# A change to a kernel

A Trainium2 kernel in raw Bass. Each change is traced through the code before it is run; then its result is given, and at the end why.

## The inputs

The reference program's inputs, by name, type and shape:

~~~text
L0_attn_x: float32 [4, 1024, 128]
L0_attn_W_in: float32 [128, 512]
L0_attn_conv_w: float32 [256, 4]
L0_attn_conv_b: float32 [256]
L0_attn_W_xproj: float32 [256, 40]
L0_attn_W_dt: float32 [8, 256]
L0_attn_b_dt: float32 [256]
L0_attn_A_log: float32 [256, 16]
L0_attn_D: float32 [256]
L0_attn_W_out: float32 [256, 128]
L0_ffn_wg: float32 [128, 8]
L0_ffn_w1: float32 [8, 128, 512]
L0_ffn_b1: float32 [8, 512]
L0_ffn_w2: float32 [8, 512, 128]
L0_ffn_b2: float32 [8, 128]
L1_attn_Wq: float32 [128, 128]
L1_attn_Wk: float32 [128, 128]
L1_attn_Wv: float32 [128, 128]
L1_attn_Wo: float32 [128, 128]
L1_attn_Wf1: float32 [128, 8]
L1_attn_Wf2: float32 [8, 128]
L1_attn_Wg1: float32 [128, 8]
L1_attn_Wg2: float32 [8, 128]
L1_attn_norm_weight: float32 [128]
L1_ffn_phi_w: float32 [2048, 128]
L1_ffn_phi_b: float32 [2048]
L1_ffn_expert_w: float32 [64, 128, 128]
L1_ffn_expert_b: float32 [64, 128]
~~~

## The kernel

This version passes the check below. Parts that the changes do not touch are left out, as marked.

~~~python
from contextlib import ExitStack
import numpy as np
import concourse.bass as bass
from concourse import mybir
F32 = mybir.dt.float32
BF16 = mybir.dt.bfloat16
U32 = mybir.dt.uint32
ALU = mybir.AluOpType
ACT = mybir.ActivationFunctionType
AX = mybir.AxisListType.X
P = 128
CHUNK = 512
EPS = 1e-5
LOWEST = -3.0e38
BATCH, TIME, D = 4, 1024, 128
TOKENS = BATCH * TIME
TILES = TOKENS // P
PER_BATCH = TIME // P
HALVES = TIME // CHUNK
CHUNKS = TOKENS // CHUNK
PER_CHUNK = CHUNK // P
E, K, H = 8, 2, 512
HB = H // P
CAP = K * (TOKENS // E)
SLOTS = E * CAP
ROW = D + 1
EC = CAP // CHUNK
FAR = float(1 << 20)
DI, DS, DCONV, RANK = 256, 16, 4, 8
DT = DI // P
CONV_PAD = DCONV - 1
HEADS, HD = 16, 8
NEXP, PSLOT = 64, 32
SOFT = NEXP * PSLOT
ST = SOFT // P
EPT = P // PSLOT
NH = NEXP // 2
UNITS = 2 * TILES
RING = 4
HW = SOFT // 2
GROUP = 4
PUT = 8
ENGINES = 5
KEPT = (0, 2, 3, 5)
GROUPS = BATCH * DT
SCANS = GROUPS * DS
NW = 6
NB = 4
def build(nc, a, out, disp, ytok, bvals):
    with ExitStack() as ctx:
        def sb(name, shape, dt=F32):
            return ctx.enter_context(nc.sbuf_tensor(name, shape, dt))
        sems = {}
        def sem(name):
            if name not in sems:
                sems[name] = ctx.enter_context(nc.semaphore(name))
            return sems[name]
        def ds(start, size):
            return bass.ds(start, size)
        def repeat(eng, n, body):
            body(0, True)
            with eng.Fori(1, n) as i:
                body(i, False)
        X = sb("X", [P, TILES, D])
        XN = sb("XN", [P, TILES, ROW])
        XT = sb("XT", [P, BATCH, CONV_PAD + TIME])
        ps = ctx.enter_context(nc.psum_tensor("ps", [P, 8, CHUNK], F32))
        loads = [[], []]
        def resident(name, shape, src, dt=F32):
            t = sb("c_" + name, shape, dt)
            full = t[tuple(slice(None) for _ in shape)]
            loads[name not in ("ident", "rev", "wg", "row_id")].append((full, src))
            return t
# ... lines 74 to 117 left out
        ARENA = 120 * 256
        arena = sb("arena", [P, ARENA])
        class Cut:
            def __init__(self):
                self.at = 0
# ... lines 123 to 198 left out
        NKV = 4
# ... lines 200 to 219 left out
        cut.at = NEXP * D
        Lc = cut([RING, HW])
        xts = cut([2, P])
        xns = cut([2, P])
# ... lines 224 to 226 left out
        Dd = cut([RING, HW])
        mD = cut([RING, NH])
        sD = cut([RING, NH])
        rD = cut([RING, NH])
        mxC = cut([2, TILES, PSLOT])
        mCs = cut([TILES, 2 * PSLOT], BF16)
        flat = arena[:, 0:NEXP * D]
        t8 = flat[:, 0:4096].rearrange("p (a b) -> p a b", b=CHUNK)
# ... lines 235 to 238 left out
        def pbank(i, n=1):
            return ps[:, i, :] if n == 1 else ps[:, i:i + n, :].rearrange("p a b -> p (a b)")
        def over(t, n):
            return t.unsqueeze(2).to_broadcast([t.shape[0], t.shape[1], n])
        def below(i, n):
            return isinstance(i, int) and i < n
        def dispatch_loop(eng, units):
            units(0)
            units(1)
            with eng.Fori(2, UNITS // RING - 1) as i:
                units(i)
            units(UNITS // RING - 1)
        def stage_end(eng, k):
            eng.drain().then_inc(sem("stage"), 1)
            eng.wait_ge(sem("stage"), ENGINES * (k + 1))
        def hold(eng, s, value):
            eng.wait_ge(s, value)
            if not isinstance(value, int):
                eng.nop(nofuse=True)
        def tap(d, h, j):
            return u_pad[:, d, CHUNK * h + j:CHUNK * (h + 1) + j]
        class Chain:
            def __init__(self, eng, name):
                self.eng, self.sem, self.n = eng, sem(name), 0
            def __call__(self, ins):
                self.n += 1
                ins.then_inc(self.sem, 1)
                self.eng.wait_ge(self.sem, self.n)
        def unit(g):
            return g // (DT * DS), g // DS % DT, g % DS
        block = ctx.enter_context(nc.Block())
        @block.sync
        def _(sp_):
# ... lines 272 to 276 left out
            def clear(m):
                for t, name in ((disp[m], "disp_zero"), (ytok[m], "ytok_zero")):
                    width = t.shape[1]
                    sp_.dma_start(t.rearrange("(p a) d -> p a d", p=P),
                                  zero[:, 0:width].unsqueeze(1).to_broadcast([P, SLOTS // P, width])).then_inc(sem(name), 16)
# ... lines 282 to 288 left out
                def weights(e, b):
                    sp_.dma_start(w1s[:, b, :], a["L0_ffn_w1"][ds(e, 1), :, :].rearrange("a d h -> (a d) h"))\
                        .then_inc(sem(f"w_in{b}"), 16)
                    sp_.dma_start(w2s[:, b, :, :], a["L0_ffn_w2"][ds(e, 1), :, :].rearrange("a (k p) d -> p (a k) d", p=P))\
                        .then_inc(sem(f"w_in{b}"), 16)
# ... lines 294 to 297 left out
                def pair(i, first, last=False):
                    for p in range(2):
                        for c in range(EC):
                            if not (first and p == 0):
                                sp_.wait_ge(sem("d_T"), 16 * m + 4 * i + 2 * p + c - 1)
                                sp_.wait_ge(sem("y_at"), 16 * m + 4 * i + 2 * p + c - 1)
                            sp_.dma_start(dtile[:, c, :, :], dsp[:, ds(4 * i + 2 * p + c, 1), :, :].rearrange("p a j d -> p (a j) d"))\
                                .then_inc(sem(f"d_in{c}"), 16)
                        if not (first and p == 0) and not (last and p == 1):
                            sp_.wait_ge(sem("l2"), 16 * m + 4 * i + 2 * p)
                            weights(2 * i + p + 1, 1 - p)
# ... lines 309 to 335 left out
            def soft(k, last=False):
                sp_.dma_start(We, a["L1_ffn_expert_w"].rearrange("n d h -> d n h")).then_inc(sem("we"), 16)
                ebs = a["L1_ffn_expert_b"].rearrange("(s j) h -> j s h", j=EPT)
                for j in range(EPT):
                    sp_.dma_start(eb[PSLOT * j:PSLOT * (j + 1), :, :], ebs[j].partition_broadcast(PSLOT))\
                        .then_inc(sem("we"), 16)
                if not last:
                    stage_end(sp_, k + 1)
# ... lines 344 to 353 left out
        def _(pool):
# ... lines 355 to 371 left out
                def store(i, first):
                    for c in range(EC):
                        hold(pool, sem("y_out"), 16 * m + EC * i + c + 1)
                        for j in range(PER_CHUNK):
                            pool.indirect_dma_start(
                                ytok[m], bass.IndirectOffsetOnAxis(ap=y_at[:, PER_CHUNK * c + j:PER_CHUNK * c + j + 1], axis=0),
                                yo[:, c, j, :], None, bounds_check=K * TOKENS - 1, oob_is_err=False)\
                                .then_inc(sem(f"y_put{c}"), 16)
# ... lines 380 to 392 left out
            def input_term(g):
                b, d, n = unit(g)
                hold(pool, sem("dtu"), g // DS + 1)
                hold(pool, sem(f"row_in{g % NB}"), 16 * (g // NB + 2))
                if g >= NW:
                    hold(pool, sem("ysum"), g + 1 - NW)
                pool.tensor_tensor(w[g % NW], dtu[:, g // DS % 2, :], Bs[:, g % NB, :], ALU.mult).then_inc(sem("dBu"), 1)
            def output_term(g):
                hold(pool, sem("scan"), g + 1)
                hold(pool, sem("Cs"), g // 2 + 1)
                pool.tensor_tensor(w[g % NW], w[g % NW], Cs[:, g // 2 % 2, :], ALU.mult).then_inc(sem("hC_odd"), 1)
# ... lines 404 to 414 left out
            def soft(s, k):
                base = UNITS * s
                def normalise(u, r):
                    hold(pool, sem("rD"), u + 1)
                    if not below(u, RING):
                        hold(pool, sem("slotX"), u + 1 - RING)
                    pool.tensor_tensor(Dd[:, r, :].rearrange("p (n q) -> p n q", q=PSLOT),
                                       Ed[:, r, :].rearrange("p (n q) -> p n q", q=PSLOT),
                                       over(rD[:, r, :], PSLOT), ALU.mult).then_inc(sem("Dd"), 1)
                def shift(u, r):
                    hold(pool, sem("mD"), u + 1)
                    if not below(u, RING):
                        hold(pool, sem("Dd"), u + 1 - RING)
                    pool.tensor_tensor(Ed[:, r, :].rearrange("p (n q) -> p n q", q=PSLOT),
                                       Lc[:, r, :].rearrange("p (n q) -> p n q", q=PSLOT),
                                       over(mD[:, r, :], PSLOT), ALU.subtract).then_inc(sem("Es"), 1)
                def units(i):
                    for r in range(RING):
                        u = base + RING * i + r
                        shift(u, r)
                        if not below(RING * i + r, 2):
                            normalise(u - 2, (r - 2) % RING)
                dispatch_loop(pool, units)
                for r in (2, 3):
                    normalise(base + UNITS - RING + r, r)
                if s == 0:
                    stage_end(pool, k + 1)
            soft(0, 3)
            def gla(b, first):
                for v in range(HD):
                    hold(pool, sem("kv_scan"), HD * b + v + 1)
                    pool.tensor_tensor(kv[:, v % NKV, :], q_s[:, ds(b, 1), :].rearrange("p a t -> p (a t)"), kv[:, v % NKV, :],
                                       ALU.mult).then_inc(sem("qS"), 1)
# ... lines 448 to 451 left out
        def _(act):
            chain = Chain(act, "act_chain")
            act.preload_act_table_set("natural_log_exp_and_others")
            def ln_scale(n, c):
                hold(act, sem("ln_var"), 8 * n + c + 1)
                act.activation(ln_s[:, 6, ds(4 * c, 4)], ln_s[:, 5, ds(4 * c, 4)], ACT.Ln).then_inc(sem("ln_ln"), 1)
                hold(act, sem("ln_ln"), 8 * n + c + 1)
                act.activation(ln_s[:, 7, ds(4 * c, 4)], ln_s[:, 6, ds(4 * c, 4)], ACT.Exp, scale=-0.5)\
                    .then_inc(sem("ln_rstd"), 1)
            def ln_copies(n, b, h, bank):
                c = 2 * b + h
                if n in KEPT:
                    hold(act, sem("ln_x"), 8 * n + c + 1)
                    act.activation(XN[:, ds(4 * c, 4), 0:D], stage[:, h, :].rearrange("p (j d) -> p j d", d=D),
                                   ACT.Copy).then_inc(sem("ln_keep"), 1)
                hold(act, sem("ln_T"), 8 * n + c + 1)
                act.activation(XT[:, ds(b, 1), CONV_PAD + CHUNK * h:CONV_PAD + CHUNK * (h + 1)].rearrange("p a t -> p (a t)"),
                               pbank(bank), ACT.Copy).then_inc(sem("ln_XT"), 1)
# ... lines 470 to 482 left out
                def evac_T(v, c):
                    hold(act, sem("d_T"), v + 1)
                    act.activation(dT[:, c, :], pbank(c), ACT.Copy).then_inc(sem("dT"), 1)
                base = 16 * m
                evac_T(base, 0)
                def chunks(i, first, last=False):
                    for p in range(2):
                        for c in range(EC):
                            v = base + 4 * i + 2 * p + c
                            for hb in (0, 2):
                                hold(act, sem("l1"), HB * v + hb + 1)
                                act.activation(hT[:, c, hb, :], pbank(2 + hb), ACT.Relu,
                                               bias=b1[:, ds(2 * i + p, 1), hb:hb + 1].rearrange("p a b -> p (a b)"))\
                                    .then_inc(sem("hT_act"), 1)
                            if not (last and p == 1 and c == EC - 1):
                                evac_T(v + 1, 1 - c)
# ... lines 499 to 535 left out
            def low_rank(v, b, h):
                hold(act, sem("bc_ps"), v + 1)
                act.activation(BCs[0:96, ds(b * TIME + CHUNK * h, CHUNK)], pbank(6 + h)[0:96, :], ACT.Copy).then_inc(sem("dts"), 1)
                act.activation(dts[0:RANK, ds(b, 1), CHUNK * h:CHUNK * (h + 1)].rearrange("p a t -> p (a t)"),
                               pbank(6 + h)[96:96 + RANK, :], ACT.Copy).then_inc(sem("dts"), 1)
                act.activation(Bf[:, ds(b * TIME + CHUNK * h, CHUNK)], pbank(6 + h)[0:DS, :], ACT.Copy).then_inc(sem("dts"), 1)
# ... lines 542 to 545 left out
            def magnitude(v, h, d):
                hold(act, sem("x_ps"), DT * v + d + 1)
                act.activation(sp_ln[:, h, d, :], pbank(DT * h + d), ACT.Abs, bias=b_dt[:, d:d + 1]).then_inc(sem("sp1"), 1)
            def softplus(b, first, last=False):
                for h in range(HALVES):
                    v = 2 * b + h
                    hold(act, sem("sp1"), DT * v + 2)
                    act.activation(sp_ln[:, h, :, :], sp_ln[:, h, :, :], ACT.Exp, scale=-1.0).then_inc(sem("sp2"), 1)
                    if not (last and h == 1):
                        if not (first and h == 0):
                            hold(act, sem("delta"), DT * v)
                        for d in range(DT):
                            magnitude(v + 1, 1 - h, d)
                    hold(act, sem("sp2"), v + 1)
                    act.activation(sp_ln[:, h, :, :], sp_ln[:, h, :, :], ACT.Ln, bias=1.0).then_inc(sem("sp3"), 1)
            hold(act, sem("BCs"), CHUNKS)
            for d in range(DT):
                magnitude(0, 0, d)
            softplus(0, True)
            with act.Fori(1, BATCH - 1) as i:
                softplus(i, False)
            softplus(BATCH - 1, False, True)
            hold(act, sem("pre_all"), 1)
            def decay(g):
                b, d, n = unit(g)
                if g >= 2:
                    hold(act, sem("scan"), g - 1)
                act.activation(pbank(2 + 2 * (g % 2), 2), dlt[d][:, TIME * b:TIME * (b + 1)], ACT.Exp, scale=A_neg[:, d, n:n + 1])\
                    .then_inc(sem("dA"), 1)
            def output_gate(g):
                hold(act, sem("bc"), g)
                if g // 2 >= 2:
                    hold(act, sem("hC_odd"), g // 2 - 1)
                act.activation(Cs[:, g // 2 % 2, :], pbank(0, 2), ACT.Copy).then_inc(sem("Cs"), 1)
            decay(0)
            decay(1)
            for g in range(0, SCANS, 2):
                output_gate(g + 1)
                if g + 2 < SCANS:
                    decay(g + 2)
                    decay(g + 3)
            for c in range(CHUNKS):
                ln_scale(2, c)
                if c:
                    ln_copies(2, (c - 1) // 2, (c - 1) % 2, 6)
            ln_copies(2, BATCH - 1, 1, 6)
            stage_end(act, 2)
            experts(1, 2)
            def soft(s, k):
                base = UNITS * s
                def copy_xt(t, r):
                    if not below(t, 2):
                        hold(act, sem("L"), base + 2 * t - 2)
                    act.activation(xts[:, r, :], XT[:, ds(t // PER_BATCH, 1), ds(CONV_PAD + (P * t) % TIME, P)]
                                   .rearrange("p a t -> p (a t)"), ACT.Copy).then_inc(sem("xts"), 1)
                def copy_xn(t, r):
                    if not below(t, 2):
                        hold(act, sem("slotX"), base + 2 * t - 2)
                    act.activation(xns[:, r, :], XN[:, ds(t, 1), 0:D].rearrange("p a d -> p (a d)"),
                                   ACT.Copy).then_inc(sem("xns"), 1)
                def copy_L(u, r):
                    hold(act, sem("L"), base + u + 1)
                    if not below(u, RING):
                        hold(act, sem("Es"), base + u + 1 - RING)
                        hold(act, sem("mxC"), base + u + 1 - RING)
                    act.activation(Lc[:, r, :], pbank(2 * (r % 2), 2), ACT.Copy).then_inc(sem("Lc"), 1)
                def units(i):
                    last = isinstance(i, int) and i == UNITS // RING - 1
                    for r in range(RING):
                        u = RING * i + r
                        if not (last and r == RING - 1):
                            copy_L(u + 1, (r + 1) % RING)
                        if r % 2 == 0:
                            if not last:
                                copy_xt(2 * i + 2 + r // 2, r // 2)
                            if not below(u, 1):
                                copy_xn(2 * i - 1 + r // 2, 1 - r // 2)
                        hold(act, sem("Es"), base + u + 1)
                        act.activation(Ed[:, r, :], Ed[:, r, :], ACT.Exp).then_inc(sem("Ed"), 1)
                copy_xt(0, 0)
                copy_xt(1, 1)
                copy_L(0, 0)
                dispatch_loop(act, units)
                copy_xn(TILES - 1, 1)
                for g in range(4):
                    hold(act, sem("mCT_ps"), 4 * s + g + 1)
                    act.activation(mCT[0:64, 1024 * g:1024 * (g + 1)], pbank(4 + g).bitcast(BF16)[0:64, :], ACT.Copy)\
                        .then_inc(sem("mCT"), 1)
                    if g % 2 == 1:
                        h = g // 2
                        hold(act, sem("slot_c"), 2 * s + h + 1)
                        act.activation(slotB[:, 1024 * h:1024 * (h + 1)], slotA[:, 1024 * h:1024 * (h + 1)], ACT.Square)\
                            .then_inc(sem("slot_sq"), 1)
                for h in range(2):
                    hold(act, sem("slot_v"), 2 * s + h + 1)
                    chain(act.activation(slotB[:, 1024 * h:1024 * (h + 1)], pbank(4 + 2 * h, 2), ACT.Ln, bias=eps[:, :]))
                    act.activation(slotB[:, 1024 * h:1024 * (h + 1)], slotB[:, 1024 * h:1024 * (h + 1)], ACT.Exp,
                                   scale=-0.5).then_inc(sem("slot_r"), 1)
                def slots_tanh():
                    for h in range(2):
                        hold(act, sem("slot_n"), 2 * s + h + 1)
                        act.activation(slotA[:, 1024 * h:1024 * (h + 1)], slotA[:, 1024 * h:1024 * (h + 1)], ACT.Tanh)\
                            .then_inc(sem("slot_t"), 1)
                    act.preload_act_table_set("natural_log_exp_and_others")
                def exp_T(v, c, first, before=None, beside=None, at=0):
                    for t in range(ST):
                        if beside and t == at:
                            beside()
                        if before and t == ST - 4:
                            ln_scale(4, 2 * before[0] + before[1])
                        hold(act, sem("LT"), ST * v + t + 1)
                        if t == 0 and not first:
                            hold(act, sem("yT_ps"), v - 1)
                        act.activation(Ec[c][:, t, :], pbank(t % 4), ACT.Exp, bias=phi_bc[:, t:t + 1])\
                            .then_inc(sem("Ec"), 1)
                def finish(v):
                    hold(act, sem("Z"), v + 1)
                    act.activation(lnz, pbank(4), ACT.Ln).then_inc(sem("lnz"), 1)
                    hold(act, sem("lnz"), v + 1)
                    act.activation(Rz, lnz, ACT.Exp, scale=-1.0).then_inc(sem("Rz"), 1)
                def copy_y(v):
                    hold(act, sem("yT_ps"), v + 1)
                    act.activation(yT, pbank(5), ACT.Copy).then_inc(sem("yT"), 1)
                base = CHUNKS * s
                exp_T(base, 0, True, beside=slots_tanh, at=12)
                hold(act, sem("Yt"), 4 * (s + 1))
                exp_T(base + 1, 1, True, beside=lambda: finish(base), at=9)
                copy_y(base)
                finish(base + 1)
# ... lines 675 to 730 left out
        def _(dve):
# ... lines 732 to 752 left out
            def ln_apply(n, c, h):
                v = 8 * n + c
                dve.wait_ge(sem("ln_rstd"), v + 1)
                if not (isinstance(v, int) and v < 2):
                    dve.wait_ge(sem("ln_T"), v - 1)
                    if n in KEPT and not (isinstance(c, int) and c < 2):
                        dve.wait_ge(sem("ln_keep"), 8 * KEPT.index(n) + c - 1)
                for j in range(PER_CHUNK):
                    t = 4 * c + j
                    ins = dve.tensor_scalar(stage[:, h, D * j:D * (j + 1)], X[:, ds(t, 1), :].rearrange("p a d -> p (a d)"),
                                            ln_s[:, 8, ds(t, 1)], ln_s[:, 7, ds(t, 1)], ALU.subtract, ALU.mult)
                ins.then_inc(sem("ln_x"), 1)
# ... lines 765 to 798 left out
            def experts(m, k):
# ... lines 800 to 807 left out
                for q, top in enumerate((m1, m2)):
                    src = lg if q == 0 else g8[2]
                    mq = mask[:, q, :].rearrange("p (t e) -> p t e", e=E)
                    chain(dve.tensor_reduce(top, src, AX, ALU.max))
                    chain(dve.tensor_tensor(g8[0], src, over(top, E), ALU.is_equal))
                    chain(dve.tensor_tensor(g8[1], g8[0], revb, ALU.mult))
                    chain(dve.tensor_reduce(rank[:, q, :], g8[1], AX, ALU.max))
                    chain(dve.tensor_tensor(mq, g8[1], over(rank[:, q, :], E), ALU.is_equal))
                    dve.nop().then_inc(sem("masks"), 1)
# ... lines 817 to 830 left out
                    chain(dve.tensor_tensor(tmp[:, at], loc[:, at], mask[:, q, :], ALU.mult))
                    chain(dve.tensor_reduce(place[:, q, :], tmp[:, at].rearrange("p (t e) -> p t e", e=E), AX, ALU.add))
                    dve.tensor_scalar(ok[:, q, :], place[:, q, :], CAP + 0.5, None, ALU.is_lt)
                    dve.tensor_scalar(lc[:, q, :], place[:, q, :], float(CAP), -1.0, ALU.min, ALU.add)
# ... lines 835 to 853 left out
                def places(v, c, loaded, used):
                    rows = dtile[:, c, :, D]
                    dve.wait_ge(sem(f"d_in{c}"), 16 * loaded)
                    if not below(v, 1):
                        dve.wait_ge(sem("y_at"), v)
                    if not below(used, 1):
                        dve.wait_ge(sem(f"y_put{c}"), 16 * PER_CHUNK * used)
                    dve.tensor_scalar(empty, rows, 0.5, FAR, ALU.is_lt, ALU.mult).then_inc(sem("empty"), 1)
                    dve.wait_ge(sem("empty"), v + 1)
                    dve.scalar_tensor_tensor(y_at[:, PER_CHUNK * c:PER_CHUNK * (c + 1)], rows, -1.0, empty, ALU.add, ALU.add)\
                        .then_inc(sem("y_at"), 1)
                def chunks(i, first):
                    for p in range(2):
                        for c in range(EC):
                            r = 4 * i + 2 * p + c
                            v = sbase + r
                            for hb in (1, 3):
                                dve.wait_ge(sem("l1"), HB * v + hb + 1)
                                dve.tensor_scalar(hT[:, c, hb, :], pbank(2 + hb),
                                                  b1[:, ds(2 * i + p, 1), hb:hb + 1].rearrange("p a b -> p (a b)"), 0.0,
                                                  ALU.add, ALU.max).then_inc(sem("hT_dve"), 1)
                            places(v, c, 8 * m + 2 * i + p + 1, 8 * m + 2 * i + p)
                            if not (first and p == 0 and c == 0):
                                e = 2 * i + p if c == 1 else 2 * i + p - 1
                                add_bias(v - 1, 1 - c, e, 8 * m + 2 * i + p if c == 1 else 8 * m + 2 * i + p - 1)
                def add_bias(v, c, e, stored):
                    dve.wait_ge(sem("l2"), v + 1)
                    if not below(stored, 1):
                        dve.wait_ge(sem(f"y_put{c}"), 16 * PER_CHUNK * stored)
                    dve.tensor_tensor(yo[:, c, :, :], pbank(6 + c).rearrange("p (j d) -> p j d", d=D),
                                      b2[:, ds(e, 1), :].to_broadcast([P, PER_CHUNK, D]), ALU.add).then_inc(sem("y_out"), 1)
# ... lines 885 to 898 left out
            def split_bc(v, b, h):
                S = BCs[:, ds(b * TIME + CHUNK * h, CHUNK)]
                dve.wait_ge(sem("dts"), 3 * (v + 1))
                if not below(v, 1):
                    dve.wait_ge(sem("BCs"), v)
                dve.tensor_tensor(bcf[0:96, :], pbank(6 + h)[0:96, :], S[0:96, :], ALU.subtract).then_inc(sem("bc_rest"), 1)
                dve.wait_ge(sem("bc_rest"), v + 1)
                dve.tensor_copy(bcm[64:96, :], bcf[64:96, :]).then_inc(sem("bc_mid"), 1)
                dve.tensor_copy(S[32:64, :], bcf[32:64, :])
                dve.wait_ge(sem("bc_mid"), v + 1)
                dve.tensor_tensor(S[64:96, :], bcf[64:96, :], bcm[64:96, :], ALU.subtract).then_inc(sem("BCs"), 1)
            def project(b, first):
                for h in range(HALVES):
                    v = 2 * b + h
                    for j in range(1, DCONV):
                        for d in range(DT):
                            dve.wait_ge(sem(f"tap{d}"), 3 * v + j)
                            dve.scalar_tensor_tensor(cacc[:, d, :], tap(d, h, j), conv_w[:, d, j:j + 1], cacc[:, d, :],
                                                     ALU.mult, ALU.add).then_inc(sem(f"conv{d}" if j == DCONV - 1 else f"tap{d}"), 1)
                    if not (first and h == 0):
                        split_bc(v - 1, b if h else b - 1, 1 - h)
            repeat(dve, BATCH, project)
            split_bc(CHUNKS - 1, BATCH - 1, 1)
            def deltas(b, first):
                for h in range(HALVES):
                    v = 2 * b + h
                    for d in range(DT):
                        dve.wait_ge(sem("sp1"), DT * v + d + 1)
                        dve.tensor_scalar(sp_relu[:, h, d, :], pbank(DT * h + d), b_dt[:, d:d + 1], 0.0, ALU.add, ALU.max)\
                            .then_inc(sem("relu"), 1)
                    dve.wait_ge(sem("relu"), DT * (v + 1))
                    dve.wait_ge(sem("sp3"), v + 1)
                    for d in range(DT):
                        dve.tensor_tensor(dlt[d][:, ds(b * TIME + CHUNK * h, CHUNK)], sp_relu[:, h, d, :], sp_ln[:, h, d, :],
                                          ALU.add).then_inc(sem("delta"), 1)
            dve.wait_ge(sem("stored"), 16 * CHUNKS)
            repeat(dve, BATCH, deltas)
            dve.wait_ge(sem("delta"), DT * CHUNKS)
            dve.wait_ge(sem("BCs"), CHUNKS)
            dve.wait_ge(sem("uc"), DT * CHUNKS)
            dve.wait_ge(sem("x_ps"), DT * CHUNKS)
            dve.nop().then_inc(sem("pre_all"), 1)
            def steps_times_u(q):
                b, d = q // DT, q % DT
                if q >= 2:
                    dve.wait_ge(sem("dBu"), DS * (q - 1))
                dve.tensor_tensor(dtu[:, q % 2, :], dlt[d][:, TIME * b:TIME * (b + 1)], uc[:, d, b, :], ALU.mult)\
                    .then_inc(sem("dtu"), 1)
            def scan(g):
                dve.wait_ge(sem("dA"), g + 1)
                dve.wait_ge(sem("dBu"), g + 1)
                dve.tensor_tensor_scan(w[g % NW], pbank(2 + 2 * (g % 2), 2), w[g % NW], 0.0, ALU.mult, ALU.add)\
                    .then_inc(sem("scan"), 1)
            def output_term(g):
                dve.wait_ge(sem("scan"), g + 1)
                dve.wait_ge(sem("bc"), g + 2)
                dve.tensor_tensor(w[g % NW], w[g % NW], pbank(0, 2), ALU.mult).then_inc(sem("hC_even"), 1)
            def gated(q):
                b, d = q // DT, q % DT
                dve.wait_ge(sem("ysum"), DS * (q + 1))
                dve.tensor_tensor(uc[:, d, b, :], pbank(6, 2), zs[:, d, b, :], ALU.mult).then_inc(sem("yz"), 1)
            dve.wait_ge(sem("zs"), DT * CHUNKS)
            steps_times_u(0)
            steps_times_u(1)
            for g in range(0, SCANS, 2):
                q = g // DS
                scan(g)
                scan(g + 1)
                output_term(g)
                if q and g % DS == 0:
                    gated(q - 1)
                if q and g % DS == 4 and q + 1 < GROUPS:
                    steps_times_u(q + 1)
            gated(GROUPS - 1)
            for c in range(CHUNKS):
                dve.wait_ge(sem("m_out"), c + 1)
                xb = X[:, 4 * c:4 * (c + 1), :]
                chain(dve.tensor_tensor(xb, xb, pbank(c % 4).rearrange("p (j d) -> p j d", d=D), ALU.add))
                dve.nop().then_inc(sem("m_add"), 1)
                ln_statistics(2, c)
                if c:
                    ln_apply(2, c - 1, (c - 1) % 2)
            ln_apply(2, CHUNKS - 1, 1)
            stage_end(dve, 2)
            experts(1, 2)
            def soft(s, k):
                base = UNITS * s
                def maxima(u, t, r):
                    dve.wait_ge(sem("Lc"), u + 1)
                    if not below(u, RING):
                        dve.wait_ge(sem("Es"), u + 1 - RING)
                    dve.tensor_reduce(mD[:, r, :], Lc[:, r, :].rearrange("p (n q) -> p n q", q=PSLOT), AX, ALU.max)\
                        .then_inc(sem("mD"), 1)
                    dve.tensor_reduce(mxC[:, r % 2, ds(t, 1), :].rearrange("p a q -> p (a q)"),
                                      Lc[:, r, :].rearrange("p (n q) -> p q n", q=PSLOT), AX, ALU.max).then_inc(sem("mxC"), 1)
                def sums(u, r):
                    dve.wait_ge(sem("Ed"), u + 1)
                    dve.tensor_reduce(sD[:, r, :], Ed[:, r, :].rearrange("p (n q) -> p n q", q=PSLOT), AX, ALU.add)\
                        .then_inc(sem("sD"), 1)
                    dve.wait_ge(sem("sD"), u + 1)
                    dve.reciprocal(rD[:, r, :], sD[:, r, :]).then_inc(sem("rD"), 1)
                def units(i):
                    for r in range(RING):
                        u = base + RING * i + r
                        maxima(u, 2 * i + r // 2, r)
                        if not below(RING * i + r, 1):
                            sums(u - 1, (r - 1) % RING)
                dispatch_loop(dve, units)
                sums(base + UNITS - 1, RING - 1)
                dve.wait_ge(sem("slotX"), UNITS * (s + 1))
                for h in range(2):
                    dve.tensor_scalar(slotX[:, HW * h:HW * (h + 1)], pbank(4 + 2 * h, 2), -33000.0, 65000.0,
                                      ALU.max, ALU.min).then_inc(sem("clipped"), 1)
                chain(dve.memset(mCT[64:P, :], 0.0))
                dve.wait_ge(sem("mxC"), UNITS * (s + 1))
                chain(dve.tensor_tensor(mxC[:, 0, :, :], mxC[:, 0, :, :], mxC[:, 1, :, :], ALU.max))
                chain(dve.tensor_scalar(mCs[:, :, 0:PSLOT], mxC[:, 0, :, :], -1.0, None, ALU.mult))
                dve.scalar_tensor_tensor(mCs[:, :, PSLOT:2 * PSLOT], mxC[:, 0, :, :], -1.0, mCs[:, :, 0:PSLOT],
                                         ALU.mult, ALU.subtract).then_inc(sem("mCs"), 1)
                for h in range(2):
                    dve.wait_ge(sem("slot_m"), 2 * s + h + 1)
                    dve.tensor_tensor(slotA[:, 1024 * h:1024 * (h + 1)], slotX[:, 1024 * h:1024 * (h + 1)], pbank(2 * h, 2),
                                      ALU.subtract).then_inc(sem("slot_c"), 1)
                for h in range(2):
                    dve.wait_ge(sem("slot_r"), 2 * s + h + 1)
                    dve.tensor_tensor(slotA[:, 1024 * h:1024 * (h + 1)], slotA[:, 1024 * h:1024 * (h + 1)],
                                      slotB[:, 1024 * h:1024 * (h + 1)], ALU.mult).then_inc(sem("slot_n"), 1)
                for g in range(4):
                    dve.wait_ge(sem("Yt_ps"), 4 * s + g + 1)
                    if g == 0:
                        dve.wait_ge(sem("we"), 16 * (1 + EPT) * (s + 1))
                    dve.tensor_tensor(Yt[:, 4 * g:4 * (g + 1), :], pbank(4 + g).rearrange("p (s h) -> p s h", h=D),
                                      eb[:, 4 * g:4 * (g + 1), :], ALU.add).then_inc(sem("Yt"), 1)
                base = CHUNKS * s
                def normalise(v, c):
                    ec = Ec[c]
                    for j, (dst, lo, hi) in enumerate(((t8[:, 0:4, :], ec[:, 0:4, :], ec[:, 4:8, :]),
                                                       (t8[:, 4:8, :], ec[:, 8:12, :], ec[:, 12:16, :]),
                                                       (t4, t8[:, 0:4, :], t8[:, 4:8, :]),
                                                       (t2, t4[:, 0:2, :], t4[:, 2:4, :]), (t1, t2[:, 0, :], t2[:, 1, :]))):
                        if j < 2:
                            dve.wait_ge(sem("Ec"), ST * v + 8 * (j + 1))
                        else:
                            dve.wait_ge(sem("tree"), 5 * v + j)
                        dve.tensor_tensor(dst, lo, hi, ALU.add).then_inc(sem("tree"), 1)
                    dve.wait_ge(sem("Rz"), v + 1)
                    for g in range(2):
                        half = ec[:, 8 * g:8 * (g + 1), :]
                        dve.tensor_tensor(half, half, Rz.unsqueeze(1).to_broadcast([P, ST // 2, CHUNK]), ALU.mult)\
                            .then_inc(sem("C"), 1)
                def residual(v, i2, c):
                    dve.wait_ge(sem("y_tok"), v + 1)
                    xb = X[:, ds(8 * i2 + 4 * c, 4), :]
                    dve.scalar_tensor_tensor(xb, pbank(6).rearrange("p (j d) -> p j d", d=D), 0.5, xb, ALU.mult, ALU.add)\
                        .then_inc(sem("s_add"), 1)
                    if s == 0:
                        dve.wait_ge(sem("s_add"), v + 1)
                        ln_statistics(4, 2 * i2 + c)
                normalise(base, 0)
# ... lines 1058 to 1080 left out
            def gla_in(b, first):
                for h in range(HALVES):
                    v = 2 * b + h
                    for j, (t, c) in enumerate(((q_s, float(HD) ** -0.5), (k_s, 1.0))):
                        dve.wait_ge(sem("qk_sig"), 2 * v + j + 1)
                        dve.scalar_tensor_tensor(t[:, ds(b, 1), CHUNK * h:CHUNK * (h + 1)].rearrange("p a t -> p (a t)"),
                                                 pbank(j), c, sg[:, j, :], ALU.mult, ALU.mult).then_inc(sem("qk"), 1)
# ... lines 1088 to 1091 left out
            def gated(b):
                dve.wait_ge(sem("osum"), HD * (b + 1))
                dve.tensor_tensor(og[:, ds(b, 1), :].rearrange("p a t -> p (a t)"), g_s[:, ds(b, 1), :].rearrange("p a t -> p (a t)"),
                                  pbank(4, 2), ALU.mult).then_inc(sem("og"), 1)
            def heads(v):
                dve.wait_ge(sem("rms"), v + 1)
                if v > 1:
                    dve.wait_ge(sem("a_out"), v - 1)
                dve.scalar_tensor_tensor(nrm[:, v % 2, :], og[:, v // 2, CHUNK * (v % 2):CHUNK * (v % 2 + 1)],
                                         norm_w[:, 0:1], rms[:, 1, :], ALU.mult, ALU.mult).then_inc(sem("nrm"), 1)
            def attended(v):
                dve.wait_ge(sem("a_out"), v + 1)
                xb = X[:, 4 * v:4 * (v + 1), :]
                dve.tensor_tensor(xb, xb, pbank(7).rearrange("p (j d) -> p j d", d=D), ALU.add).then_inc(sem("a_add"), 1)
                dve.wait_ge(sem("a_add"), v + 1)
                ln_statistics(5, v)
# ... lines 1108 to 1140 left out
        def _(pe):
            pe.wait_ge(sem("ones"), 4)
            pe.wait_ge(sem("consts0"), 16 * len(loads[0]))
            def ln_turn(n, c, h, bank):
                v = 8 * n + c
                pe.wait_ge(sem("ln_x"), v + 1)
                if not (isinstance(v, int) and v == 0):
                    pe.wait_ge(sem("ln_XT"), v)
                for j in range(PER_CHUNK):
                    ins = pe.transpose(pbank(bank)[:, P * j:P * (j + 1)], stage[:, h, P * j:P * (j + 1)], ident[:, :])
                ins.then_inc(sem("ln_T"), 1)
            def gates(n, c):
                pe.wait_ge(sem("ln_XT"), 8 * n + c + 1)
                for t in range(PER_CHUNK * c, PER_CHUNK * (c + 1)):
                    b, j = t // PER_BATCH, t % PER_BATCH
                    ins = pe.matmul(pbank(7)[:, E * t:E * (t + 1)], XT[:, b, CONV_PAD + P * j:CONV_PAD + P * (j + 1)], wg[:, :],
                                    start=True, stop=True)
                if c == CHUNKS - 1:
                    ins.then_inc(sem("logits"), 1)
# ... lines 1160 to 1165 left out
            def xt(b, h, shift=0):
                return XT[:, ds(b, 1), CONV_PAD + CHUNK * h - shift:CONV_PAD + CHUNK * (h + 1) - shift].rearrange("p a t -> p (a t)")
# ... lines 1168 to 1174 left out
                def turn(v, c, loaded):
                    pe.wait_ge(sem(f"d_in{c}"), 16 * loaded)
                    if not (isinstance(v, int) and v < 2):
                        pe.wait_ge(sem("dT"), v - 1)
                    for j in range(PER_CHUNK):
                        ins = pe.transpose(pbank(c)[:, P * j:P * (j + 1)], dtile[:, c, j, 0:D], ident[:, :])
                    ins.then_inc(sem("d_T"), 1)
                def layer1(v, c, p):
                    pe.wait_ge(sem("dT"), v + 1)
                    for hb in range(HB):
                        if not (isinstance(v, int) and v == 0):
                            pe.wait_ge(sem("hT_act" if hb % 2 == 0 else "hT_dve"), 2 * v - 1 + hb // 2)
                        pe.matmul(pbank(2 + hb), w1s[:, p, P * hb:P * (hb + 1)], dT[:, c, :], start=True, stop=True)\
                            .then_inc(sem("l1"), 1)
                def layer2(v, c, p):
                    pe.wait_ge(sem("hT_act"), 2 * (v + 1))
                    pe.wait_ge(sem("hT_dve"), 2 * (v + 1))
                    if not (isinstance(v, int) and v < 2):
                        pe.wait_ge(sem("y_out"), v - 1)
                    for j in range(PER_CHUNK):
                        for hb in range(HB):
                            ins = pe.matmul(pbank(6 + c)[:, P * j:P * (j + 1)], hT[:, c, hb, P * j:P * (j + 1)], w2s[:, p, hb, :],
                                            start=(hb == 0), stop=(hb == HB - 1))
                    ins.then_inc(sem("l2"), 1)
                pe.wait_ge(sem("slots"), K * (m + 1))
                turn(base, 0, 8 * m + 1)
                def chunks(i, first, last=False):
                    for p in range(2):
                        for c in range(EC):
                            v = base + 4 * i + 2 * p + c
                            if c == 0:
                                pe.wait_ge(sem(f"w_in{p}"), 32 * (4 * m + i + 1))
                            layer1(v, c, p)
                            if not (last and p == 1 and c == 1):
                                turn(v + 1, 1 - c, 8 * m + 2 * i + p + 1 + c)
                            if not (first and p == 0 and c == 0):
                                layer2(v - 1, 1 - c, p if c == 1 else 1 - p)
# ... lines 1212 to 1234 left out
            def low_rank(v, b, h):
                pe.wait_ge(sem("uc"), DT * (v + 1))
                if not below(v, 2):
                    pe.wait_ge(sem("bc_rest"), v - 1)
                for d in range(DT):
                    ins = pe.matmul(pbank(6 + h)[0:96 + RANK, :], W_bc3[:, d, :],
                                    uc[:, d, ds(b, 1), CHUNK * h:CHUNK * (h + 1)].rearrange("p a t -> p (a t)"),
                                    start=(d == 0), stop=(d == DT - 1))
                ins.then_inc(sem("bc_ps"), 1)
# ... lines 1244 to 1247 left out
            def steps(b, first):
                for h in range(HALVES):
                    v = 2 * b + h
                    hold(pe, sem("dts"), 3 * (v + 1))
                    for d in range(DT):
                        if not first:
                            hold(pe, sem("relu"), DT * (v - 2) + d + 1)
                        pe.matmul(pbank(DT * h + d), W_dt[:, P * d:P * (d + 1)],
                                  dts[0:RANK, ds(b, 1), CHUNK * h:CHUNK * (h + 1)].rearrange("p a t -> p (a t)"),
                                  start=True, stop=True).then_inc(sem("x_ps"), 1)
            repeat(pe, BATCH, steps)
            pe.wait_ge(sem("pre_all"), 1)
            def spread(g):
                b, d, n = unit(g)
                if g % 2:
                    if g > 1:
                        pe.wait_ge(sem("hC_even"), g // 2)
                else:
                    pe.wait_ge(sem("Cs"), g // 2 + 1)
                for h in range(HALVES):
                    ins = pe.matmul(pbank(h), row32[:, DS + n:DS + n + 1].to_broadcast([96, P]),
                                    BCs[0:96, TIME * b + CHUNK * h:TIME * b + CHUNK * (h + 1)], start=True, stop=True)
                ins.then_inc(sem("bc"), 1)
            def skip(q):
                b, d = q // DT, q % DT
                if q:
                    pe.wait_ge(sem("yz"), q)
                for h in range(HALVES):
                    pe.matmul(pbank(6 + h), diag_D[:, d, :], uc[:, d, b, CHUNK * h:CHUNK * (h + 1)], start=True, stop=False)
            def add(g):
                pe.wait_ge(sem("hC_odd" if g % 2 else "hC_even"), g // 2 + 1)
                for h in range(HALVES):
                    ins = pe.matmul(pbank(6 + h), ident[:, :], w[g % NW][:, CHUNK * h:CHUNK * (h + 1)],
                                    start=False, stop=(g % DS == DS - 1))
                ins.then_inc(sem("ysum"), 1)
            for g in range(0, SCANS, 2):
                spread(g + 1)
                if g:
                    if g % DS == 2:
                        skip(g // DS)
                    add(g - 2)
                spread(g)
                if g:
                    add(g - 1)
            add(SCANS - 2)
            add(SCANS - 1)
            pe.wait_ge(sem("yz"), GROUPS)
            for c in range(CHUNKS):
                if c >= 4:
                    pe.wait_ge(sem("m_add"), c - 3)
                for j in range(PER_CHUNK):
                    t = PER_CHUNK * c + j
                    at = P * (t % PER_BATCH)
                    for d in range(DT):
                        ins = pe.matmul(pbank(c % 4)[:, P * j:P * (j + 1)], uc[:, d, t // PER_BATCH, at:at + P], W_out[:, d, :],
                                        start=(d == 0), stop=(d == DT - 1))
                ins.then_inc(sem("m_out"), 1)
                if c > 1:
                    ln_turn(2, c - 2, c % 2, 6)
                if c > 2:
                    gates(2, c - 3)
            for c in range(CHUNKS - 3, CHUNKS):
                if c > CHUNKS - 3:
                    ln_turn(2, c, c % 2, 6)
                gates(2, c)
            stage_end(pe, 2)
            experts(1, 2)
            def soft(s, k):
                base = UNITS * s
                pe.wait_ge(sem("consts1"), 16 * (len(loads[1]) + 1))
                def logits(u, t, r):
                    h = r % 2
                    if h == 0:
                        pe.wait_ge(sem("xts"), TILES * s + t + 1)
                    if not below(u, 2):
                        pe.wait_ge(sem("Lc"), u - 1)
                    for c in range(2):
                        at = HW * h + CHUNK * c
                        pe.matmul(pbank(2 * h + c), xts[:, r // 2, :], phiT[:, at:at + CHUNK], start=True, stop=False)
                        ins = pe.matmul(pbank(2 * h + c), onesb[:, :], phi_b3[:, at:at + CHUNK], start=False, stop=True)
                    ins.then_inc(sem("L"), 1)
                def gather(u, t, r, start, stop):
                    h = r % 2
                    pe.wait_ge(sem("Dd"), u + 1)
                    if h == 0:
                        pe.wait_ge(sem("xns"), TILES * s + t + 1)
                    for c in range(2):
                        ins = pe.matmul(pbank(4 + 2 * h + c), xns[:, r // 2, :], Dd[:, r, CHUNK * c:CHUNK * (c + 1)],
                                        start=start, stop=stop, skip_group_check=True)
                    ins.then_inc(sem("slotX"), 1)
                def units(i):
                    for r in range(RING):
                        u = base + RING * i + r
                        t = 2 * i + r // 2
                        logits(u, t, r)
                        if not below(i, 1):
                            gather(u - RING, t - 2, r, below(t - 2, 1), False)
                dispatch_loop(pe, units)
                for r in range(RING):
                    gather(base + UNITS - RING + r, TILES - 2 + r // 2, r, False, r >= 2)
                for h in range(2):
                    pe.wait_ge(sem("clipped"), 2 * s + h + 1)
                    for c in range(2):
                        at = 1024 * h + CHUNK * c
                        ins = pe.matmul(pbank(2 * h + c), mean_w[:, :], slotX[:, at:at + CHUNK], start=True, stop=True)
                    ins.then_inc(sem("slot_m"), 1)
                pe.wait_ge(sem("mCs"), s + 1)
                for g in range(4):
                    for j in range(8):
                        ins = pe.transpose(pbank(4 + g).bitcast(BF16)[0:64, P * j:P * (j + 1)], mCs[:, 8 * g + j, :], identb[:, :])
                    ins.then_inc(sem("mCT_ps"), 1)
                for h in range(2):
                    pe.wait_ge(sem("mCT"), 4 * s + 2 * (h + 1))
                    pe.wait_ge(sem("slot_sq"), 2 * s + h + 1)
                    for c in range(2):
                        at = 1024 * h + CHUNK * c
                        ins = pe.matmul(pbank(4 + 2 * h + c), mean_w[:, :], slotB[:, at:at + CHUNK], start=True, stop=True)
                    ins.then_inc(sem("slot_v"), 1)
                base = CHUNKS * s
                def logits_T(v, b, c, early, beside=None):
                    for t in range(ST):
                        if beside and t == 9:
                            beside()
                        if not (early and t < 4):
                            pe.wait_ge(sem("Ec"), ST * v + t - 3)
                        pe.matmul(pbank(t % 4), phiT[:, P * t:P * (t + 1)], xt(b, c), start=True, stop=False)
                        pe.matmul(pbank(t % 4), row128[:, :],
                                  mCT[:, ds(b * TIME + CHUNK * c, CHUNK)], start=False, stop=True).then_inc(sem("LT"), 1)
                def slot_outputs():
                    pe.wait_ge(sem("slot_r"), 2 * (s + 1))
                    pe.wait_ge(sem("we"), 16 * (1 + EPT) * (s + 1))
                    for g in range(4):
                        pe.wait_ge(sem("slot_t"), 2 * s + g // 2 + 1)
                        for t in range(4):
                            for j in range(EPT):
                                n = EPT * (4 * g + t) + j
                                ins = pe.matmul(pbank(4 + g)[PSLOT * j:PSLOT * (j + 1), P * t:P * (t + 1)],
                                                slotA[:, PSLOT * n:PSLOT * (n + 1)], We[:, n, :], start=True, stop=True,
                                                skip_group_check=True)
                        ins.then_inc(sem("Yt_ps"), 1)
                def total(v):
                    pe.wait_ge(sem("tree"), 5 * (v + 1))
                    pe.matmul(pbank(4), same_p[:, :], t1, start=True, stop=True).then_inc(sem("Z"), 1)
                def combine(v, c, early):
                    if not early:
                        pe.wait_ge(sem("yT"), v)
                    for t in range(ST):
                        if t % 8 == 0:
                            pe.wait_ge(sem("C"), 2 * v + t // 8 + 1)
                        ins = pe.matmul(pbank(5), Yt[:, t, :], Ec[c][:, t, :], start=(t == 0), stop=(t == ST - 1))
                    ins.then_inc(sem("yT_ps"), 1)
                def turn_y(v, early):
                    pe.wait_ge(sem("yT"), v + 1)
                    if not early:
                        pe.wait_ge(sem("s_add"), v)
                    for j in range(PER_CHUNK):
                        ins = pe.transpose(pbank(6)[:, P * j:P * (j + 1)], yT[:, P * j:P * (j + 1)], ident[:, :])
                    ins.then_inc(sem("y_tok"), 1)
# ... lines 1406 to 1449 left out
            def values(n, b, v):
                if not below(n, 2):
                    pe.wait_ge(sem("kv"), n - 1)
                for h in range(HALVES):
                    ins = pe.matmul(pbank(2 * (v % 2) + h), Wvv[:, v, :], xt(b, h), start=True, stop=True)
                ins.then_inc(sem("vb"), 1)
            def mean_square(v):
                pe.wait_ge(sem("sq"), v + 1)
                if v:
                    pe.wait_ge(sem("rms0"), v)
                if v > 1 and v % 2 == 0:
                    pe.wait_ge(sem("ln_XT"), 8 * 5 + v)
                pe.matmul(pbank(6), head_mean[:, :], sq[:, v % 2, :], start=True, stop=True).then_inc(sem("ms"), 1)
            def project_heads(v):
                pe.wait_ge(sem("nrm"), v + 1)
                if v:
                    pe.wait_ge(sem("a_add"), v)
                for j in range(PER_CHUNK):
                    ins = pe.matmul(pbank(7)[:, P * j:P * (j + 1)], nrm[:, v % 2, P * j:P * (j + 1)], Wo[:, :], start=True, stop=True)
                ins.then_inc(sem("a_out"), 1)
# ... lines 1470 to 1504 left out
def constants():
# ... lines 1506 to 1511 left out
    return {
# ... lines 1513 to 1516 left out
        "k_row32": (np.arange(96)[:, None] % 32 == np.arange(32)[None, :]).astype(f),
        "k_same_p": (i[:, None] % PSLOT == i[None, :] % PSLOT).astype(f),
        "k_head_mean": (i[:, None] // HD == i[None, :] // HD).astype(f) / HD,
        "k_head_sum": hs,
    }
def kernel(**inputs):
# ... lines 1523 to 1540 left out
    for name, v in arrays.items():
        named["in_" + name] = v
        a[name] = nc.dram_tensor("in_" + name, v.shape, mybir.dt.from_np(v.dtype), kind="ExternalInput").ap()
    out = nc.dram_tensor("out_x", (BATCH, TIME, D), F32, kind="ExternalOutput").ap()
    disp = [nc.dram_tensor(f"slot_inputs{m}", (SLOTS, ROW), F32, kind="Internal").ap() for m in range(2)]
    ytok = [nc.dram_tensor(f"token_outputs{m}", (K * TOKENS, D), F32, kind="Internal").ap() for m in range(2)]
    bvals = nc.dram_tensor("input_gates", (DS, TOKENS), F32, kind="Internal").ap()
# ... lines 1548 to 1551 left out
~~~

## The check

Each version is built for the chip and then run in the instruction-level simulator with its race detector on. The run must end, and the outputs must be finite and agree with the reference within bounds. A version can fail by a data race, a semaphore race, a deadlock, NaN or inf, wrong values, a read of memory that it has not written, or a refusal by the build. The simulator fills memory that was never written with NaN and refuses most reads of bytes that still belong to an earlier tile.

## Change 1, to the kernel above

~~~diff
--- before.py
+++ after.py
@@ -607,7 +607,7 @@
                     hold(act, sem("L"), base + u + 1)
                     if not below(u, RING):
                         hold(act, sem("Es"), base + u + 1 - RING)
-                        hold(act, sem("mxC"), base + u + 1 - RING)
+                        hold(act, sem("mD"), base + u + 1 - RING)
                     act.activation(Lc[:, r, :], pbank(2 * (r % 2), 2), ACT.Copy).then_inc(sem("Lc"), 1)
                 def units(i):
                     last = isinstance(i, int) and i == UNITS // RING - 1
@@ -984,13 +984,15 @@
             def soft(s, k):
                 base = UNITS * s
                 def maxima(u, t, r):
+                    dve.wait_ge(sem("L"), u + 1)
+                    dve.tensor_reduce(mxC[:, r % 2, ds(t, 1), :].rearrange("p a q -> p (a q)"),
+                                      pbank(2 * (r % 2), 2).rearrange("p (n q) -> p q n", q=PSLOT), AX, ALU.max)\
+                        .then_inc(sem("mxC"), 1)
                     dve.wait_ge(sem("Lc"), u + 1)
                     if not below(u, RING):
                         dve.wait_ge(sem("Es"), u + 1 - RING)
                     dve.tensor_reduce(mD[:, r, :], Lc[:, r, :].rearrange("p (n q) -> p n q", q=PSLOT), AX, ALU.max)\
                         .then_inc(sem("mD"), 1)
-                    dve.tensor_reduce(mxC[:, r % 2, ds(t, 1), :].rearrange("p a q -> p (a q)"),
-                                      Lc[:, r, :].rearrange("p (n q) -> p q n", q=PSLOT), AX, ALU.max).then_inc(sem("mxC"), 1)
                 def sums(u, r):
                     dve.wait_ge(sem("Ed"), u + 1)
                     dve.tensor_reduce(sD[:, r, :], Ed[:, r, :].rearrange("p (n q) -> p n q", q=PSLOT), AX, ALU.add)\
@@ -1321,6 +1323,7 @@
                         pe.wait_ge(sem("xts"), TILES * s + t + 1)
                     if not below(u, 2):
                         pe.wait_ge(sem("Lc"), u - 1)
+                        pe.wait_ge(sem("mxC"), u - 1)
                     for c in range(2):
                         at = HW * h + CHUNK * c
                         pe.matmul(pbank(2 * h + c), xts[:, r // 2, :], phiT[:, at:at + CHUNK], start=True, stop=False)
~~~

### Trace

1. The diff, hunk by hunk.
 - ACT `copy_L`: the second reuse wait on `Lc[:, r, :]` moves from `mxC` to `mD`, same value.
 - DVE `maxima`: the `mxC` reduction moves first, waits on `L` at u+1, and reads `pbank(2 * (r % 2), 2)` (banks 0-1 or 2-3) instead of `Lc[:, r, :]`. The `mD` reduction is unchanged.
 - PE `logits`: for u >= 2 a wait `mxC >= u - 1` is added before banks 0-3 are rewritten.

2. Hunk 1: is each reader of an `Lc` slot covered before it is overwritten? The readers are now Pool `shift` (increments `Es`) and DVE's `mD` reduction. For u=4, `copy_L` waits `Es >= 1` and `mD >= 1`, which is unit 0 done by both. For u=63 it waits for 60, which is unit 59, the previous holder of slot 3. In the second pass base is 64 and the counts carry over: one `mD` per unit. The `mxC` reduction no longer touches `Lc`, so dropping its wait loses nothing. `over(mD...)` in `shift` is guarded by `mD >= u+1`. Closed.

3. Hunk 3: are banks protected from PE's rewrite? Unit u uses r = u % 4 and bank pair 2*(r%2), so units u and u-2 share a pair. `logits(2)` waits `Lc >= 1` (ACT finished unit 0) and `mxC >= 1` (DVE finished unit 0). `logits(63)` waits for 62 of each, unit 61 done. Only the `mxC` reduction increments `mxC`, once per unit, in DVE order. In the second pass u starts at 64, so the wait is for 63, already met. Closed.

4. Could the waits form a cycle? `mxC` of unit u needs `L >= u+1`, which `logits(u)` posts, and that needs unit u-2 only. The DVE queue reaches `maxima(u)` after `sums(u-2)`, issued behind `maxima(u-1)`. This needs `Ed >= u-1`, hence ACT's exp of unit u-2. ACT issues `copy_L(u-1)` before that exp, needing `L >= u`. `logits(u-1)` waits for `mxC >= u-2`, unit u-3, issued by DVE earlier. PE's `gather(u - RING)` follows `logits(u)` and waits for `Dd >= u-3`, which comes from unit u-4. `copy_L(4)` needs `mD >= 1`. Every edge points back; no deadlock is seen.

5. Operand and data of the moved read. Two PSUM banks hold 1024 fp32 per partition, contiguous after `pbank(i, 2)`; `"p (n q) -> p q n"` with q=32 gives n=32, the same view as on `Lc`. VectorE can read PSUM, and this is its only tensor input. The output is `mxC[:, r % 2, t]` in SBUF, 32 values. The second matmul of each bank group, with `stop=True`, precedes the `L` increment on the last matmul. `mxC` stays exact, since `Lc` was a plain fp32 copy. Values are right if the read is undisturbed.

6. Who else is in that bank pair during the new read? ACT issues
 `hold(act, sem("L"), base + u + 1)` then `act.activation(Lc[:, r, :], pbank(2 * (r % 2), 2), ACT.Copy)`.
 DVE now issues `dve.wait_ge(sem("L"), u + 1)` then the reduce from the same `pbank(2 * (r % 2), 2)`.
 For u=0 both wait for `L >= 1` and both read banks 0-1 on all 128 partitions. DVE's wait for `Lc >= 1` now comes after its PSUM read, and ACT's copy waits for no DVE increment of that unit. Nothing orders the two.

7. Is read against read harmless? The Trainium skill's PSUM page says not: two engines on one bank and quadrant at once collide, ScalarE read with VectorE read included, with an error and mostly wrong reader data. The reduce walks n with stride 32 across both banks, so it revisits bank 0 and bank 1 throughout its 1024 elements, while ACT streams bank 0 and then bank 1. Disjoint timing is not given.

8. Does another path separate them in later units? For u=1 ACT waits `L >= 2`, as does DVE. For u=30, `copy_L` waits `mD >= 27` and DVE's reduce waits `L >= 31` after `sums(28)`. `sums(28)` needs `Ed >= 29`, and ACT issues `copy_L(29)`, not `copy_L(30)`, before that exp. `copy_L(30)` is therefore unordered with the unit-30 reduce. The last unit, 63, has the same form.
 Elsewhere shared banks are chained: `deltas` waits `sp1` and `split_bc` waits `dts` before DVE reads what ACT reads.

9. Weighing: slot reuse, bank rewrite, counts and operand form close. The fault is ACT and DVE on banks 0-1 (then 2-3) released by the same `L` value. It appears at the first unit of `soft(0, 3)`. The residual doubt is whether the race detector counts two reads of a bank as a conflict. The forecast is a PSUM bank conflict between ScalarE's `copy_L` and VectorE's `mxC` reduction.

Verdict before the run: it fails with a data race (chance of passing: 13 in 100).

### Result

The version failed with a data race.

~~~text
PsumBankConflict: PSUM bank conflict (core 0): Activation READ(ps) and the earlier DVE READ(ps) both use PSUM bank 0, partitions 0-31, and nothing orders them: the earlier instruction is DVE instruction #1131 and engine Activation is only synchronized with DVE instructions through #1130.
Prior Instruction I-7310 : DVE TensorReduce wait:S[L]>=1 out=[dt.float32@arena_set+23936:[[30720, 128], [1, 32]]] in=[dt.float32@ps_set:[[4096, 128], [1, 32], [32, 32]]] op=AluOpType.max axis=AxisListType.X  update:S[mxC]++1
Current Instruction I-3634 : ACT Activation wait:S[L]>=1 out=[dt.float32@arena_set+8192:[[30720, 128], [1, 1024]]] in=[dt.float32@ps_set:[[4096, 128], [1, 1024]], 0, 1, 0] func=ActivationFunctionType.Copy  update:S[Lc]++1
~~~

## Trying a fix

Step 6 already found this fault. DVE #1131 is the `mxC` reduction and waits `L>=1`; Activation I-3634 is `copy_L`, with the same wait and synchronized only through DVE #1130. Both read bank 0. The reduction must follow the copy, so `Lc` must replace its new `L` wait.

~~~diff
--- before.py
+++ after.py
@@ -985,9 +985,8 @@
                 base = UNITS * s
                 def maxima(u, t, r):
-                    dve.wait_ge(sem("L"), u + 1)
+                    dve.wait_ge(sem("Lc"), u + 1)
                     dve.tensor_reduce(mxC[:, r % 2, ds(t, 1), :].rearrange("p a q -> p (a q)"),
                                       pbank(2 * (r % 2), 2).rearrange("p (n q) -> p q n", q=PSLOT), AX, ALU.max)\
                         .then_inc(sem("mxC"), 1)
-                    dve.wait_ge(sem("Lc"), u + 1)
                     if not below(u, RING):
                         dve.wait_ge(sem("Es"), u + 1 - RING)
~~~

`Lc >= u + 1` puts the bank read after `copy_L(u)` and still covers the `mD` read. `copy_L(u + 2)` needs `L`, whose matmuls wait for `mxC >= u + 1`, so the next copy is ordered too. The wait cycle stays open, since `copy_L(u)` needs only older `mD` and `Es` counts. Later writers of banks 0-3 wait for `clipped`, behind every reduction. The remaining risk is a fault hidden after unit 0, which seems small. Chance of passing: 92 in 100.

The patched version passed the check.

The pass confirms that waiting for `Lc` separates the two readers; the patched version was not run on a chip. The patch cures the fault and keeps the PSUM read, giving up only its possible overlap with ACT's copy of the same unit. The forecast's "needs only older `mD` and `Es` counts" is false: `copy_L(u)` also holds `L`, which `logits(u)` posts after waiting for `mxC >= u - 1`. The try's "The reduction must follow the copy" is too strict: either order separates the two reads, and a wait in `copy_L(u)` for `mxC >= u + 1` would also have ordered them. The added PE wait was not tested alone.

## Why change 1 failed

The deciding rule is in the message and in the Trainium skill's PSUM page: two engines on one bank and quadrant must be ordered, read against read included. Before the change ACT was the only reader of these banks in the dispatch loop, and DVE read the SBUF copy after its `Lc` wait. The page measured overlapping ScalarE and VectorE reads on trn2 raising the collision error and mostly returning wrong data. A chip would likely be harmed when the reads overlap; this kernel was not run there.

The trace in hindsight. The forecast was right. Step 6 decided it, step 7 supplied the rule, and the result settles step 9's doubt "whether the race detector counts two reads of a bank as a conflict". Recounted: unit 30 gives `mD >= 27`, `L >= 31` and `Ed >= 29`; unit 63 gives 60 for slot reuse and 62 for bank reuse. The patched version keeps the waits of steps 2 and 3, so its pass supports the slot and bank reuse claims, though it does not prove each wait needed. Step 4's "that needs unit u-2 only" is too narrow: for even units `logits` also waits for `xts`, whose copy ACT issues behind older units, so no cycle follows. The failing run's message shows unit 0 only, so step 8's later units rest on the code. The deciding steps 6 and 7 rest on printed lines and the PSUM page; step 8's "Elsewhere shared banks are chained" checks only two printed places and cannot cover the left-out lines.

To carry over. When a second engine's read is moved from an SBUF copy to the PSUM bank that the copy came from, check that one of the two readers is ordered after the other's completion, in either direction, since two unordered reads of one bank and quadrant conflict; the matmul semaphore that releases both does not order them.
